# A change to a kernel

A Trainium2 kernel in raw Bass. Each change is traced through the code before it is run; then its result is given, and at the end why.

## The inputs

The reference program's inputs, by name, type and shape:

~~~text
x: float32 [8, 512, 256]
ctx_1024: float32 [8, 512, 256]
mask_Bx1xSxS2_ik1: int32 [8, 1, 512, 512]
L0_attn_ln_w: float32 [256]
L0_attn_ln_b: float32 [256]
L0_attn_in_proj_w: float32 [1288, 256]
L0_attn_conv_w: float32 [768, 4]
L0_attn_conv_b: float32 [768]
L0_attn_dt_bias: float32 [8]
L0_attn_A_log: float32 [8]
L0_attn_D: float32 [8]
L0_attn_norm_w: float32 [512]
L0_attn_out_proj_w: float32 [256, 512]
L0_xattn_adj: float32 [512, 512]
L0_xattn_Wq: float32 [256, 256]
L0_xattn_bq: float32 [256]
L0_xattn_Wk: float32 [256, 256]
L0_xattn_bk: float32 [256]
L0_xattn_Wv: float32 [256, 256]
L0_xattn_bv: float32 [256]
L0_xattn_Wo: float32 [256, 256]
L0_xattn_bo: float32 [256]
L0_ffn_tile_sigs: float32 [8, 32]
L0_ffn_W: float32 [8, 256, 256]
L0_ffn_b: float32 [8, 256]
~~~

## The kernel

This version passes the check below. Parts that the changes do not touch are left out, as marked.

~~~python
from contextlib import ExitStack
import numpy as np
import concourse.bass as bass
from concourse import mybir
F32 = mybir.dt.float32
F32R = mybir.dt.float32r
I32 = mybir.dt.int32
U32 = mybir.dt.uint32
ALU = mybir.AluOpType
ACT = mybir.ActivationFunctionType
AX = mybir.AxisListType
P = 128
B, S, E = 8, 512, 256
C = S // P
KE = E // P
DI, DS, NH, HD, DC = 512, 128, 8, 64, 4
KI = DI // P
CT = (DI + 2 * DS) // P
AH, AD = 16, 16
HG = 4
G = AH // HG
VW = 32
UNITS = C * AH
GROUPS = C * G
HP = AH // 2
PRE = 3
RING = 4
LAG = 3
PV = HG + LAG
OUT = AH + LAG
EVAC_DVE = (1, 5, 7, 11, 15)
NT = 8
PD = 32
EPS = 1e-5
MASKED = -1e30
SEG = 32
SEGS = S // SEG + NT
BLOCKS = SEGS * SEG // P
PAIRS = BLOCKS * B // 2
BUFS = 5
ROW = B * E
RT = dict(slot=P, first=NT, seg_at=S // SEG, seg=SEGS, before=NT * NT, block_at=BLOCKS - 1, blk=BLOCKS, blk_slot=BLOCKS, pos1=C)
CONV_ORDER = (4, 5, 0, 1, 2, 3)
ROUTE_B = B - 2
ONCE = {"cwb": 0, "prep": 0, "rload": ROUTE_B, "r0": ROUTE_B, "r1": ROUTE_B, "r2": ROUTE_B, "r3": ROUTE_B}
def conv_split(b):
    return ((4, 1), (5, 0, 2, 3)) if b == 0 else ((4, 0, 2, 3), (5, 1))
TICKS = 20
STAGES = {
# ... lines 50 to 88 left out
FIRST = {
# ... lines 90 to 130 left out
LEAD = 96
SLOTS = LEAD + B * UNITS + 16
def schedule():
    when = {e: [[] for _ in range(SLOTS)] for e in ("sp", "pe", "act", "dve", "pool")}
# ... lines 135 to 149 left out
WHEN = schedule()
M_BANKS = 2
S_BANKS = 3
M_TILES = {}
# ... lines 154 to 163 left out
def build(nc, t):
    ctx = ExitStack()
    with ctx:
        def sb(name, shape, dt=F32):
            return ctx.enter_context(nc.sbuf_tensor(name, shape, dt))
        def sem(name):
            return ctx.enter_context(nc.semaphore(name))
        q_d = nc.dram_tensor("q_d", (B, C, 2, E, P), F32, kind="Internal").ap()
        k_d = nc.dram_tensor("k_d", (B, 2, E, S), F32, kind="Internal").ap()
        x2_d = nc.dram_tensor("x2_d", (S, ROW), F32, kind="Internal").ap()
# ... lines 174 to 179 left out
        wz = sb("wz", [P, KE, DI])
        wdt = sb("wdt", [P, KE, NH])
        wout = sb("wout", [P, KI, E])
        wq, wk, wv, wo = (sb(n, [P, KE, E]) for n in ("wq", "wk", "wv", "wo"))
        lnw, lnb = sb("lnw", [P, KE]), sb("lnb", [P, KE])
        cw, cb = sb("cw", [P, CT, DC]), sb("cb", [P, CT])
        dtb, nega = sb("dtb", [P, C, NH]), sb("nega", [P, NH])
        alog = sb("alog", [P, NH])
        dsk = sb("dsk", [P, NH])
        nw = sb("nw", [P, KI])
        bq, bk = sb("bq", [P, KE]), sb("bk", [P, KE])
        bvb, bob = sb("bvb", [P, E]), sb("bob", [P, E])
        x_in = sb("x_in", [P, C, E])
        ctx_in = sb("ctx_in", [P, KE, S])
        st, mv, ve, rs = sb("st", [P, C, 6]), sb("mv", [P, C, 2]), sb("ve", [P, C, 2]), sb("rs", [P, C, 2])
        xnr = sb("xnr", [P, 2, C, E])
        xn, xr = xnr[:, 0, :, :], xnr[:, 1, :, :]
        x1, xq = sb("x1", [P, C, E]), xr
        xnT = sb("xnT", [P, KE, S])
        pre = sb("pre", [P, PRE, DC - 1 + S])
        xc = sb("xc", [P, CT, S])
        th, sq = sb("th", [P, 2, S]), sb("sq", [P, DI])
        zt, zs = sb("zt", [P, 2, DI]), sb("zs", [P, DI])
        dts = sb("dts", [P, 8, C, NH])
        dt, dA = sb("dt", [P, C, NH]), sb("dA", [P, C, NH])
        ecum = sb("ecum", [P, 2, C, NH])
        L = sb("L", [P, NH, P])
# ... lines 207 to 212 left out
        ygT = sb("ygT", [P, KI, P])
        tap = ygT
        state = sb("state", [P, NH, HD])
        sdec = state
        ss, se, rr = sb("ss", [P, 1]), sb("se", [P, 1]), sb("rr", [P, 1])
        st2, mv2, ve2, r2 = sb("st2", [P, 6]), sb("mv2", [P, 2]), sb("ve2", [P, 1]), sb("r2", [P, 1])
        kf = zt
        kp = sb("kp", [P, 2, KE, S], F32R)
        xqT, qf = sb("xqT", [P, KE, P]), sb("qf", [P, KE, P])
        qp = sb("qp", [P, 2, KE, P], F32R)
        vas = [sb(f"va_{i}", [P, C, AH, VW]) for i in range(2)]
        ams = [sb(f"am_{i}", [P, C, S]) for i in range(2)]
        q_st = sb("q_st", [P, 2, HP, P], F32R)
        k_st = sb("k_st", [P, HP, S], F32R)
        T = sb("T", [P, RING, S])
        nmx = sb("nmx", [P, RING])
        PT = sb("PT", [P, 2, HG, C, P])
        OTs = sb("OTs", [P, S])
        rden = sb("rden", [P, AH])
        On = sb("On", [P, 2, AH, AD])
        OnT = sb("OnT", [P, KE, P])
        row_of, expert_of = sb("row_of", [P, BLOCKS], I32), sb("expert_of", [P, BLOCKS], I32)
        seg_expert = sb("seg_expert", [1, SEGS], I32)
        flat = PT[:, :, :, :, :].rearrange("p o h k i -> p (o h k i)")
        rt = kp[:, :, :, :].rearrange("p o k s -> p (o k s)").bitcast(F32)[:, 528:528 + sum(RT.values())]
        w_f = flat[:, 0:KE * NT * E].rearrange("p (k t e) -> p k t e", k=KE, t=NT)
        x_f = [kp[:, :, :, :].rearrange("p o k s -> p (o k s)").bitcast(F32), xnr[:, :, :, :].rearrange("p o c e -> p (o c e)"),
               xc[:, :, :].rearrange("p c s -> p (c s)")[:, 0:ROW], vas[1][:, :, :, :].rearrange("p c h v -> p (c h v)"),
               T[:, :, :].rearrange("p r s -> p (r s)")]
        seg_w = [ap[:, :, :].rearrange("p c s -> p (c s)").rearrange("p (j k e) -> p j k e", j=P // SEG, k=KE) for ap in ams]
        b_f = vas[0][:, :, :, :].rearrange("p c h v -> p (c h v)")[:, 0:BLOCKS * E].rearrange("p (k e) -> p k e", e=E)
        n_f, t_f = zt, xnT
        small = ti[:, :, :].rearrange("p h d -> p (h d)").rearrange("p (b n) -> p b n", b=2)
        st_f, mv_f = small[:, :, 0:6 * B], small[:, :, 6 * B:8 * B]
        ve_f, r_f = small[:, :, 8 * B:9 * B], small[:, :, 9 * B:10 * B]
        pm = [ctx.enter_context(nc.psum_tensor(f"pm{i}", [P, 512], F32)) for i in range(M_BANKS)]
        ps = [ctx.enter_context(nc.psum_tensor(f"ps{i}", [P, 512], F32)) for i in range(S_BANKS)]
        pt = [ctx.enter_context(nc.psum_tensor(f"pt{i}", [P, 512], F32)) for i in range(2)]
        po = ctx.enter_context(nc.psum_tensor("po", [P, 512], F32))
        ident_in, ln_in, w_in, consts, kv_in, more_consts = (sem(n) for n in ("ident_in", "ln_in", "w_in", "consts", "kv_in", "more_consts"))
        m_full = [sem(f"m_full{k}") for k in range(M_BANKS)]
        m_read = [sem(f"m_read{k}") for k in range(M_BANKS)]
        setup = {n: sem(f"setup_{n}") for n in ("act", "dve", "pool", "scaled")}
        PER = dict(
            x_loaded=16, ctx_loaded=16, mask_loaded0=16, mask_loaded1=16, stats=C, mean_var=C, var_eps=2, rstd=1, normed=C, ln_x=C, residual=1,
            conv_pool=0, tap_product=0, conv_dve=0, tanh=CT, silu=CT, z_tanh=C, dt_step=12, dt_exp=1, dt_series=2, dt_ready=4, gram_masked=C, decay_mask=2 * C, L=2 * C,
            weights=C, x_dt=C, x_decayed=C - 1, x_D=C, y_inter=C - 1, y_gated=C, sumsq=C, meansq=C, gate_rstd=C, state_decayed=C - 2,
            stats2=C, mean_var2=C, var_eps2=C, rstd2=C, query_normed=C, x1_bias=C, k_high=2, k_low=2, q_biased=C, q_high=C, q_low=C,
            v_half=2, mask_bias=C, score_bias=16, k_out=16 * 4, q_out=16 * 4 * C,
            k_in0=16 * 8, k_in1=16 * 8, k_in2=16 * 8, k_in3=16 * 8, q_in0=16 * 16, q_in1=16 * 16, score=UNITS, row_max=UNITS, probs=UNITS, turned=UNITS, evac_act=C * (AH - len(EVAC_DVE)), evac_dve=C * len(EVAC_DVE),
            pv=GROUPS, sums_out=C, sums_turned=C, recip=C, heads_normed=C,
            x2_out0=16 * 2, x2_out1=16 * 2)
        sems = {n: sem(n) for n in PER}
        def at(name, b, k):
            return max(b * PER[name] + k, 0)
        def tile(name, b):
            return M_TILES.get((name, b), 0)
        def bank(name, b):
            return pm[tile(name, b) % M_BANKS]
        def full(name, b):
            return m_full[tile(name, b) % M_BANKS]
        def read(name, b):
            return m_read[tile(name, b) % M_BANKS]
        def latest(names, b):
            return max((n for n in names if (n, b) in M_TILES), key=lambda n: M_TILES[n, b], default=names[0])
        def full_at(name, b):
            return tile(name, b) // M_BANKS + 1 if b >= 0 else 0
        def read_at(name, b):
            return full_at(name, b)
        def free_at(name, b):
            return tile(name, b) // M_BANKS
# ... lines 284 to 295 left out
        LEFT, RIGHT, OH, ST = 0, 800, 960, 1000
        def column(ap, n):
            return ap[:, :], t[n].rearrange("(k p) -> p k", p=P)
        def matrix(ap, n):
            return ap[:, :, :], t[n].rearrange("(k p) n -> p k n", p=P)
        def row(ap, n):
            return ap, t[n].partition_broadcast(P)
# ... lines 303 to 310 left out
        def total(which):
            return 16 * sum(1 for _, s_ in sp_loads + act_loads + kv_loads + more_loads if s_ is which)
        def unit(u):
            return u // AH, u % AH
        def evac_by(u):
            return "evac_dve" if u % AH in EVAC_DVE else "evac_act"
        def evac_at(u):
            return u // AH * (len(EVAC_DVE) if u % AH in EVAC_DVE else AH - len(EVAC_DVE)) + sum(1 for w in range(u % AH + 1) if (w in EVAC_DVE) == (u % AH in EVAC_DVE))
        def mt_order(mt):
            return CONV_ORDER.index(mt)
        def conv_by(mt, b):
            return "conv_pool" if mt in conv_split(b)[0] else "conv_dve"
        def conv_nth(mt, b):
            e = mt not in conv_split(b)[0]
            return sum(len(conv_split(i)[e]) for i in range(b)) + conv_split(b)[e].index(mt)
        def taps_at(mt, b, taps):
            return DC * conv_nth(mt, b) + taps if b >= 0 else 0
        with nc.allow_non_contiguous_dma("vectors of weights, once"), nc.Block() as block:
            @block.sync
            def _(sp):
                def load_x(b):
                    sp.dma_start(x_in[:, :, :], t["x"][b * S:(b + 1) * S, :].rearrange("(c p) e -> p c e", p=P)).then_inc(sems["x_loaded"], 16)
                def load_ctx(b):
                    sp.dma_start(ctx_in[:, :, :], t["ctxT"][b * E:(b + 1) * E, :].rearrange("(k p) s -> p k s", p=P)).then_inc(sems["ctx_loaded"], 16)
                def load_mask(b):
                    sp.dma_start(ams[b % 2][:, :, :].bitcast(I32), t["mask"][b * S:(b + 1) * S, :].rearrange("(c p) s -> p c s", p=P)).then_inc(sems[f"mask_loaded{b % 2}"], 16)
                def k_in(b, g):
                    for r, hl in enumerate((0, 1, 0, 1)):
                        src = k_d[b, hl, g * HG * AD:(g + 1) * HG * AD, :].rearrange("(n h d) s -> h d n s", h=2, d=AD)
                        for h in range(2):
                            sp.dma_start(k_st[(4 * h + r) * AD:(4 * h + r + 1) * AD, HG // 2 * g:HG // 2 * (g + 1), :].bitcast(F32),
                                         src[h]).then_inc(sems[f"k_in{g}"], 16)
                def q_in(b, c):
                    for r, hl in enumerate((0, 0, 1, 1)):
                        src = q_d[b, c, hl].rearrange("(n h d) s -> h d n s", h=2, d=AD)
                        for h in range(2):
                            sp.dma_start(q_st[(4 * h + r) * AD:(4 * h + r + 1) * AD, c % 2, :, :].bitcast(F32), src[h]).then_inc(sems[f"q_in{c % 2}"], 16)
                load_x(0)
                for (dst, src), loaded in sp_loads:
                    sp.dma_start(dst, src).then_inc(loaded, 16)
                load_ctx(0)
                for (dst, src), loaded in kv_loads + more_loads:
                    sp.dma_start(dst, src).then_inc(loaded, 16)
                load_mask(0)
                load_mask(1)
                def m(stg, b):
                    k = stg[0]
                    if k == "ln2r" and b + 1 < B:
                        sp.wait_ge(sems["normed"], at("normed", b, C))
                        sp.wait_ge(sems["residual"], at("residual", b, 1))
                        load_x(b + 1)
                    if k == "rload":
                        sp.wait_ge(sems["k_out"], at("k_out", b, 16 * 4))
                        sp.dma_start(pos_e, t["pe"]).then_inc(route_loads, 16)
                        sp.dma_start(sig_e, t["sigs"]).then_inc(route_loads, 16)
                        sp.dma_start(rt, t["rt"]).then_inc(route_loads, 16)
                    if k == "mask" and b >= 2:
                        sp.wait_ge(sems["row_max"], at("row_max", b - 1, 0))
                        load_mask(b)
                    if k == "ksplit":
                        sp.wait_ge(sems["k_low"], at("k_low", b, 2))
                        sp.wait_ge(sems["k_high"], at("k_high", b, 2))
                        for hl in range(2):
                            for kt in range(KE):
                                sp.dma_start(k_d[b, hl, kt * P:(kt + 1) * P, :], kp[:, hl, kt, :].bitcast(F32)).then_inc(sems["k_out"], 16)
                    if stg == ("v", 1) and b + 1 < B:
                        last = latest([("k", 0), ("k", 1), ("v", 0), ("v", 1)], b)
                        sp.wait_ge(full(last, b), full_at(last, b))
                        load_ctx(b + 1)
                    if k == "qsplit":
                        c = stg[1]
                        sp.wait_ge(sems["q_low"], at("q_low", b, c + 1))
                        sp.wait_ge(sems["q_high"], at("q_high", b, c + 1))
                        for hl in range(2):
                            for kt in range(KE):
                                sp.dma_start(q_d[b, c, hl, kt * P:(kt + 1) * P, :], qp[:, hl, kt, :].bitcast(F32)).then_inc(sems["q_out"], 16)
                    if k == "kin":
                        g = stg[1]
                        sp.wait_ge(sems["k_out"], at("k_out", b, 16 * 4))
                        sp.wait_ge(sems["score"], at("score", b, -AH + HG * (g + 1)))
                        k_in(b, g)
                    if k == "qin":
                        c = stg[1]
                        sp.wait_ge(sems["q_out"], at("q_out", b, 16 * 4 * (c + 1)))
                        sp.wait_ge(sems["score"], at("score", b, AH * (c - 1)))
                        q_in(b, c)
                    if k == "op":
                        q = stg[1]
                        sp.wait_ge(read(stg, b), read_at(stg, b))
                        sp.dma_start(x2_d[q * P:(q + 1) * P, b * E:(b + 1) * E], x1[:, q, :]).then_inc(sems[f"x2_out{q % 2}"], 16)
                for s_ in range(SLOTS):
                    for stg, b in WHEN["sp"][s_]:
                        m(stg, b)
                sp.wait_ge(sems["pv"], at("pv", B, 0))
                sp.dma_start(w_f, t["w_f"].rearrange("(k p) t e -> p k t e", p=P)).then_inc(step["f_w"], 16)
                for i in range(BUFS):
                    sp.wait_ge(f_out[i], 16 * len(range(i, BLOCKS, BUFS)))
            @block.tensor
            def _(pe):
                def mm(out, lhsT, rhs, first, last):
                    return pe.matmul(out, lhsT, rhs, start=first, stop=last)
                def m(stg, b):
# ... lines 413 to 417 left out
                    if b == 0 and k == "cum":
                        pe.wait_ge(consts, total(consts))
                        pe.wait_ge(setup["dve"], 2)
                    if b == 0 and k in ("k", "v"):
                        pe.wait_ge(kv_in, total(kv_in))
                    if b == 0 and k == "z":
                        pe.wait_ge(more_consts, total(more_consts))
                    if b == 0 and k in ("seg", "x1", "q2"):
                        pe.wait_ge(setup["scaled"], 2 + KI)
                    if k == "lnT":
                        pe.wait_ge(sems["normed"], at("normed", b, C))
# ... lines 429 to 455 left out
                    if k == "cum":
                        pe.wait_ge(read(("cum",), b), free_at(("cum",), b))
                        pe.wait_ge(sems["dt_ready"], at("dt_ready", b, 4))
                        mm(bank(("cum",), b)[:, 0:C * NH], triu[:, :], dA[:, :, :].rearrange("p c h -> p (c h)"), True, True)
                        mm(bank(("cum",), b)[:, C * NH:2 * C * NH], ones[:, :], dA[:, :, :].rearrange("p c h -> p (c h)"), True, True).then_inc(full(("cum",), b), 1)
                    if k == "k":
                        pe.wait_ge(sems["ctx_loaded"], at("ctx_loaded", b, 16))
# ... lines 463 to 482 left out
                    if k == "gx":
# ... lines 484 to 487 left out
                        mm(bank(("gb", c), b)[:, 0:P], xc[:, 4, cs], xc[:, 5, cs], True, True)
                        pe.transpose(bank(("gb", c), b)[:, P:2 * P], xc[:, 4, cs], ident[:, :]).then_inc(full(("gb", c), b), 1)
                        pe.wait_ge(read(("xt", c), b), free_at(("xt", c), b))
                        for kt in range(KI):
                            ins = pe.transpose(bank(("xt", c), b)[:, kt * P:(kt + 1) * P], xc[:, kt, cs], ident[:, :])
                        ins.then_inc(full(("xt", c), b), 1)
                    if k == "inter":
                        c = stg[1]
                        if c:
                            pe.wait_ge(read(("inter", c), b), free_at(("inter", c), b))
                            pe.wait_ge(read(("state", c - 1), b), read_at(("state", c - 1), b))
                            mm(bank(("inter", c), b)[:, :], xc[:, 5, c * P:(c + 1) * P], state[:, :, :].rearrange("p h d -> p (h d)"), True, True).then_inc(full(("inter", c), b), 1)
                    if k == "intra":
                        c = stg[1]
# ... lines 502 to 507 left out
                    if k == "state":
                        c = stg[1]
                        if c < C - 1:
                            pe.wait_ge(read(("state", c), b), free_at(("state", c), b))
                            pe.wait_ge(sems["x_decayed"], at("x_decayed", b, c + 1))
                            pe.wait_ge(read(("gb", c), b), read_at(("gb", c), b))
                            mm(bank(("state", c), b)[:, :], Bt[:, :], xw[:, :, :].rearrange("p h d -> p (h d)"), True, True).then_inc(full(("state", c), b), 1)
                    if k == "o":
                        c = stg[1]
# ... lines 517 to 572 left out
                    if k == "op":
                        q = stg[1]
                        pe.wait_ge(read(stg, b), free_at(stg, b))
                        pe.wait_ge(read(("ot", q), b), read_at(("ot", q), b))
                        for kt in range(KE):
                            ins = mm(bank(stg, b)[:, 0:E], OnT[:, kt, :], wo[:, kt, :], kt == 0, kt == KE - 1)
                        ins.then_inc(full(stg, b), 1)
                def score(a, u):
                    qt, h = unit(u)
                    if h == 0:
                        pe.wait_ge(sems[f"q_in{qt % 2}"], at(f"q_in{qt % 2}", a, 16 * 8 * (qt // 2 + 1)))
                    if qt == 0 and h % HG == 0:
                        pe.wait_ge(sems[f"k_in{h // HG}"], at(f"k_in{h // HG}", a, 16 * 8))
                    pe.wait_ge(sems["row_max"], at("row_max", a, u + 1 - S_BANKS))
                    half = slice(h % 2 * P // 2, (h % 2 + 1) * P // 2)
                    pe.matmul(ps[(a * UNITS + u) % S_BANKS][:, :], q_st[half, qt % 2, h // 2, :], k_st[half, h // 2, :], start=True, stop=True,
                              tile_position=(h % 2 * P // 2, 0)).then_inc(sems["score"], 1)
                def turn(a, u):
                    pe.wait_ge(sems["probs"], at("probs", a, u + 1))
                    pe.wait_ge(sems[evac_by(u - 2)], at(evac_by(u - 2), a, evac_at(u - 2)))
                    for kt in range(C):
                        ins = pe.transpose(pt[u % 2][:, kt * P:(kt + 1) * P], T[:, u % RING, kt * P:(kt + 1) * P], ident[:, :])
                    ins.then_inc(sems["turned"], 1)
                def pv(a, n):
                    g = n % G
                    if n == 0:
                        pe.wait_ge(sems["v_half"], at("v_half", a, 2))
                        for j in range(2):
                            pe.wait_ge(read(("v", j), a), read_at(("v", j), a))
                    for u in range(HG * n, HG * (n + 1)):
                        if u == HG * (n + 1) - 1 or evac_by(u) != evac_by(HG * (n + 1) - 1):
                            pe.wait_ge(sems[evac_by(u)], at(evac_by(u), a, evac_at(u)))
                    if g == 0:
                        pe.wait_ge(sems["heads_normed"], at("heads_normed", a, n // G))
                    for kt in range(C):
                        for hh in range(HG):
                            ins = pe.matmul(po[VW * hh:VW * (hh + 1), g * P:(g + 1) * P], vas[a % 2][:, kt, g * HG + hh, :], PT[:, n % 2, hh, kt, :],
                                            start=(kt == 0), stop=(kt == C - 1), tile_position=(0, VW * hh), skip_group_check=True)
                    ins.then_inc(sems["pv"], 1)
                def turn_out(a, qt):
                    pe.wait_ge(sems["sums_out"], at("sums_out", a, qt + 1))
                    for g in range(G):
                        ins = pe.transpose(po[:, g * P:(g + 1) * P], OTs[:, g * P:(g + 1) * P], ident[:, :])
                    ins.then_inc(sems["sums_turned"], 1)
                for s_ in range(SLOTS):
                    a, u = divmod(s_ - LEAD, UNITS)
                    if 0 <= a < B and u % 2 == 0:
                        score(a, u)
                        score(a, u + 1)
                    a, v = divmod(s_ - LEAD - LAG, UNITS)
                    if 0 <= a < B:
                        turn(a, v)
                    a, v = divmod(s_ - LEAD - PV, UNITS)
                    if 0 <= a < B and v % HG == 0:
                        pv(a, v // HG)
# ... lines 628 to 653 left out
            def _(act):
                for (dst, src), loaded in act_loads:
                    act.dma_start(dst, src).then_inc(loaded, 16)
                def m(stg, b):
                    k = stg[0]
                    if b == 0 and k == "lnT":
                        act.wait_ge(ln_in, total(ln_in))
                    if b == 0 and k == "bc":
                        act.wait_ge(setup["dve"], 3)
                    if b == 0 and k == "k":
                        act.wait_ge(kv_in, total(kv_in))
                    if b == 0 and k == "q2":
                        act.wait_ge(setup["scaled"], 2 + KI)
                    if k == "lnT":
                        last = latest([("bc", i) for i in range(CT)] + [("z", c) for c in range(C)], b - 1)
# ... lines 669 to 672 left out
                    if k == "dt1":
                        act.wait_ge(sems["dt_step"], at("dt_step", b, 2))
                        act.activation(dts[:, 2, :, :], dts[:, 1, :, :], ACT.Exp, scale=-1.0).then_inc(sems["dt_exp"], 1)
                        if b == 0:
                            act.wait_ge(consts, total(consts))
                            act.activation(nega[:, :], alog[:, :], ACT.Exp).then_inc(setup["act"], 1)
                            act.wait_ge(setup["act"], 1)
                            act.mul(nega[:, :], nega[:, :], -1.0).then_inc(setup["act"], 1)
                    if k == "bc":
                        act.wait_ge(full(stg, b), full_at(stg, b))
                        i = mt_order(stg[1])
                        was, of = CONV_ORDER[i - PRE], b if i >= PRE else b - 1
                        if of >= 0:
                            act.wait_ge(sems[conv_by(was, of)], taps_at(was, of, DC))
                        act.copy(pre[:, i % PRE, DC - 1:], bank(stg, b)[:, :]).then_inc(read(stg, b), 1)
                    if k == "z":
                        act.wait_ge(full(stg, b), full_at(stg, b))
# ... lines 690 to 723 left out
                    if k == "gate":
                        c = stg[1]
                        if b == 0 and c == 0:
                            act.wait_ge(setup["scaled"], 2 + KI)
                        act.wait_ge(sems["meansq"], at("meansq", b, c))
                        act.wait_ge(sems["y_gated"], at("y_gated", b, c + 1))
# ... lines 730 to 746 left out
                    if k == "q2":
                        c = stg[1]
                        act.wait_ge(full(("q", c), b), full_at(("q", c), b))
                        act.wait_ge(sems["q_low"], at("q_low", b, c))
                        act.activation(qf[:, 0, :], bank(("q", c), b)[:, 0:P], ACT.Identity, bias=bq[:, 0:1], scale=AD ** -0.5).then_inc(sems["q_biased"], 1)
                        act.activation(qf[:, 1, :], bank(("q", c), b)[:, P:2 * P], ACT.Identity, bias=bq[:, 1:2], scale=AD ** -0.5).then_inc(read(("q", c), b), 1)
                    if k == "r0":
                        act.wait_ge(route_loads, 16 * 3)
# ... lines 755 to 763 left out
                def silu(b, mt):
                    act.wait_ge(sems[conv_by(mt, b)], taps_at(mt, b, DC))
                    act.wait_ge(sems["silu"], at("silu", b, mt_order(mt) - 1))
                    act.activation(th[:, mt_order(mt) % 2, :], xc[:, mt, :], ACT.Tanh).then_inc(sems["tanh"], 1)
                def evac(a, v):
                    n = v // HG
                    act.wait_ge(sems["turned"], at("turned", a, v + 1))
                    act.wait_ge(sems["pv"], at("pv", a, n - 1))
                    act.copy(PT[:, n % 2, v % HG, :, :].rearrange("p k i -> p (k i)"), pt[v % 2][:, :]).then_inc(sems["evac_act"], 1)
                def take_sums(a, qt):
                    act.wait_ge(sems["pv"], at("pv", a, G * (qt + 1)))
                    act.wait_ge(sems["sums_turned"], at("sums_turned", a, qt))
                    act.copy(OTs[:, :], po[:, :]).then_inc(sems["sums_out"], 1)
                def exp(a, u):
                    act.wait_ge(sems["row_max"], at("row_max", a, u + 1))
                    act.activation(T[:, u % RING, :], T[:, u % RING, :], ACT.Exp, bias=nmx[:, u % RING:u % RING + 1], scale=-1.0).then_inc(sems["probs"], 1)
# ... lines 780 to 791 left out
                def place(k):
                    act.wait_ge(step["f_product"], B // 2 * max(0, k - 1))
                    for j in range(P // SEG):
                        expert = act.value_load(seg_expert[0:1, P // SEG * k + j:P // SEG * k + j + 1], min_val=0, max_val=NT - 1)
                        act.copy(seg_w[k % 2][:, j, :, :], w_f[:, :, bass.ds(expert, 1), :].rearrange("p k o e -> p k (o e)")).then_inc(step["f_placed"], 1)
# ... lines 797 to 807 left out
            def route(dve, stg, b):
                def then(ins):
                    ins.then_inc(step["f_routed"], 1)
                    routed[0] += 1
                    dve.wait_ge(step["f_routed"], routed[0])
                def view(at_, *shape):
                    n = int(np.prod(shape))
                    ap = tmp[:, at_:at_ + n]
                    return ap.rearrange("p (a b) -> p a b", b=shape[-1]) if len(shape) == 2 else ap
                def over(ap, shape, axis):
                    letters = {1: "p (o a) -> p o a", 2: "p (a o) -> p a o"}[axis]
                    return ap.rearrange(letters, o=1).broadcast_to(shape)
# ... lines 820 to 834 left out
                if stg[0] == "r2":
# ... lines 836 to 840 left out
                    then(dve.tensor_tensor(before, over(segs, [P, NT, NT], 1), rcol["before"].rearrange("p (a b) -> p a b", b=NT), ALU.mult))
# ... lines 842 to 855 left out
                    then(dve.tensor_tensor(right, over(rcol["blk"], [P, C, BLOCKS], 1), over(block, [P, C, BLOCKS], 2), ALU.is_equal))
                    dve.tensor_tensor(right, right, over(rcol["pos1"], [P, C, BLOCKS], 2), ALU.mult).then_inc(step["f_tables"], 1)
                    seg_n, slot_n = view(ST + 280, SEGS, NT), view(ST + 480, BLOCKS, NT)
                    seg_f, slot_f = view(ST + 540, SEGS), view(ST + 570, BLOCKS)
# ... lines 860 to 862 left out
                    then(dve.tensor_copy(seg_expert[0:1, :], seg_f[0:1, :]))
                    then(dve.tensor_tensor(slot_n, over(ends, [P, BLOCKS, NT], 1), over(rcol["blk_slot"], [P, BLOCKS, NT], 2), ALU.is_le))
                    then(dve.tensor_reduce(slot_f, slot_n, AX.X, ALU.add))
                    then(dve.tensor_scalar(slot_f, slot_f, float(NT - 1), None, ALU.min))
                    then(dve.tensor_copy(expert_of[:, :], slot_f))
                if stg[0] == "r3":
                    held, empty = view(ST + 580, BLOCKS), view(ST + 590, BLOCKS)
                    then(dve.tensor_scalar(empty, product[:, 0:BLOCKS], 0.0, 1e6, ALU.is_equal, ALU.mult))
                    dve.scalar_tensor_tensor(held, product[:, 0:BLOCKS], -1.0, empty, ALU.add, ALU.add).then_inc(read(stg, b), 1)
                    dve.wait_ge(read(stg, b), read_at(stg, b))
                    dve.tensor_copy(row_of[:, :], held).then_inc(step["f_rows"], 1)
            @block.vector
            def _(dve):
                dve.memset(nhalf[:, :], -0.5).then_inc(setup["dve"], 1)
                dve.memset(ones[:, :], 1.0).then_inc(setup["dve"], 1)
                dve.memset(pre[:, :, 0:DC - 1], 0.0).then_inc(setup["dve"], 1)
                def m(stg, b):
                    k = stg[0]
                    if k == "cwb":
                        dve.wait_ge(consts, total(consts))
                        dve.tensor_scalar(cw[:, :, :], cw[:, :, :], 0.5, None, ALU.mult).then_inc(setup["dve"], 1)
                        dve.tensor_scalar(cb[:, :], cb[:, :], 0.5, None, ALU.mult).then_inc(setup["dve"], 1)
                    if k == "prep":
                        dve.wait_ge(more_consts, total(more_consts))
                        dve.tensor_scalar(bq[:, :], bq[:, :], AD ** -0.5, None, ALU.mult).then_inc(setup["scaled"], 1)
                        dve.tensor_copy(stril[:, :], sq[:, 0:P]).then_inc(setup["scaled"], 1)
                        for kt in range(KI):
                            dve.tensor_scalar(wout[:, kt, :], wout[:, kt, :], nw[:, kt:kt + 1], 0.5, ALU.mult, ALU.mult).then_inc(setup["scaled"], 1)
                    if k in ("r1", "r2", "r3"):
                        route(dve, stg, b)
                    if b == 0 and k == "v":
                        dve.wait_ge(kv_in, total(kv_in))
                        dve.wait_ge(setup["pool"], 4)
                    if b == 0 and k == "dt1":
                        dve.wait_ge(consts, total(consts))
                    if b == 0 and stg == ("dt2", 3):
                        dve.wait_ge(setup["act"], 2)
                    if b == 0 and k == "conv":
                        dve.wait_ge(setup["dve"], 5)
                    if k == "ln1":
                        dve.wait_ge(sems["x_loaded"], at("x_loaded", b, 16))
                        for c in range(C):
                            dve.bn_stats(st[:, c, :], x_in[:, c, :]).then_inc(sems["stats"], 1)
                        dve.wait_ge(sems["ln_x"], at("ln_x", b, 0))
                        for c in range(C):
# ... lines 908 to 912 left out
                    if k == "ln2":
# ... lines 914 to 916 left out
                        for c in range(C):
                            dve.tensor_scalar(xn[:, c, :], x_in[:, c, :], mv[:, c, 0:1], rs[:, c, 1:2], ALU.subtract, ALU.mult).then_inc(sems["normed"], 1)
                    if k == "ln2r":
                        if b:
                            dve.wait_ge(full(("xqT", C - 1), b - 1), full_at(("xqT", C - 1), b - 1))
                        for c in range(C):
                            dve.tensor_scalar(xr[:, c, :], x_in[:, c, :], mv[:, c, 0:1], rs[:, c, 0:1], ALU.subtract, ALU.mult).then_inc(sems["ln_x"], 1)
                    if k == "dt1":
                        dve.wait_ge(sems["dt_ready"], at("dt_ready", b, 0))
# ... lines 926 to 929 left out
                        def step(ins):
                            ins.then_inc(sems["dt_step"], 1)
# ... lines 932 to 972 left out
                    if k == "v":
                        j = stg[1]
                        dve.wait_ge(full(("v", j), b), full_at(("v", j), b))
                        if j == 0:
                            dve.wait_ge(sems["pv"], at("pv", b - 1, 0))
                        for i in range(2):
                            ins = dve.tensor_tensor(vas[b % 2][:, 2 * j + i, :, 0:AD], bank(("v", j), b)[:, i * E:(i + 1) * E].rearrange("p (h d) -> p h d", d=AD),
# ... lines 980 to 1018 left out
                    if k == "intra":
# ... lines 1020 to 1025 left out
                        src = ti if c else xD
                        dve.tensor_tensor(ti[:, :, :], v3(bank(("intra", c), b)[:, :]), src[:, :, :], ALU.add).then_inc(read(("intra", c), b), 1)
                    if k == "state":
                        if c < C - 1:
# ... lines 1030 to 1095 left out
                def conv(b, mt):
                    src = pre[:, mt_order(mt) % PRE, :]
                    last = latest([("gb", C - 1), ("xt", C - 1), ("inter", C - 1)], b - 1)
                    dve.wait_ge(full(last, b - 1), full_at(last, b - 1))
                    dve.wait_ge(read(("bc", mt), b), read_at(("bc", mt), b))
                    dve.tensor_scalar(xc[:, mt, :], src[:, 0:S], cw[:, mt, 0:1], cb[:, mt:mt + 1], ALU.mult, ALU.add).then_inc(sems["conv_dve"], 1)
                    for j in range(1, DC):
                        dve.wait_ge(sems["conv_dve"], taps_at(mt, b, j))
                        dve.scalar_tensor_tensor(xc[:, mt, :], src[:, j:j + S], cw[:, mt, j:j + 1], xc[:, mt, :], ALU.mult, ALU.add).then_inc(sems["conv_dve"], 1)
                def silu(b, mt):
                    i = mt_order(mt)
                    dve.wait_ge(sems["tanh"], at("tanh", b, i + 1))
                    dve.scalar_tensor_tensor(xc[:, mt, :], th[:, i % 2, :], 1.0, xc[:, mt, :], ALU.add, ALU.mult).then_inc(sems["silu"], 1)
                def take_max(a, u):
                    qt, h = unit(u)
                    if u == 0:
                        dve.wait_ge(sems["score_bias"], at("score_bias", a, 16))
                    dve.wait_ge(sems["turned"], at("turned", a, u + 1 - RING))
                    dve.wait_ge(sems["score"], at("score", a, u + 1))
                    dve.tensor_tensor_reduce(T[:, u % RING, :], ps[(a * UNITS + u) % S_BANKS][:, :], ams[a % 2][:, qt, :], -1.0, 3e38, ALU.add, ALU.min, nmx[:, u % RING:u % RING + 1]).then_inc(sems["row_max"], 1)
                def evac(a, v):
                    n = v // HG
                    dve.wait_ge(sems["turned"], at("turned", a, v + 1))
                    dve.wait_ge(sems["pv"], at("pv", a, n - 1))
                    dve.tensor_copy(PT[:, n % 2, v % HG, :, :].rearrange("p k i -> p (k i)"), pt[v % 2][:, :]).then_inc(sems["evac_dve"], 1)
                def norm_heads(a, qt):
                    dve.wait_ge(sems["sums_turned"], at("sums_turned", a, qt + 1))
                    if qt >= 2:
                        dve.wait_ge(full(("ot", qt - 2), a), full_at(("ot", qt - 2), a))
                    else:
                        dve.wait_ge(full(("ot", qt + 2), a - 1), full_at(("ot", qt + 2), a - 1))
                    po3 = po[:, :].rearrange("p (h v) -> p h v", h=AH)
                    dve.reciprocal(rden[:, :], po3[:, :, AD]).then_inc(sems["recip"], 1)
                    dve.wait_ge(sems["recip"], at("recip", a, qt + 1))
                    dve.tensor_tensor(On[:, qt % 2, :, :], po3[:, :, 0:AD], rden[:, :].rearrange("p (h o) -> p h o", o=1).broadcast_to([P, AH, AD]),
                                      ALU.mult).then_inc(sems["heads_normed"], 1)
# ... lines 1132 to 1143 left out
                def stats(k, rows):
                    if rows[0] == 0:
                        dve.wait_ge(f_in[k % BUFS], 16 * (k // BUFS + 1))
                        dve.wait_ge(step["f_normed"], B * max(0, k - 1))
                    for j in rows:
                        dve.bn_stats(st_f[:, k % 2, 6 * j:6 * (j + 1)], x_f[k % BUFS][:, j * E:(j + 1) * E]).then_inc(step["f_stats"], 1)
                    for j in rows:
                        dve.wait_ge(step["f_stats"], B * k + j + 1)
                        dve.bn_aggr(mv_f[:, k % 2, 2 * j:2 * j + 2], st_f[:, k % 2, 6 * j:6 * (j + 1)]).then_inc(step["f_mean_var"], 1)
                    if rows[-1] == B - 1:
                        dve.wait_ge(step["f_mean_var"], B * (k + 1))
                        dve.tensor_scalar(ve_f[:, k % 2, :].rearrange("p (j o) -> p j o", o=1), mv_f[:, k % 2, :].rearrange("p (j o) -> p j o", o=2)[:, :, 1:2], EPS, None, ALU.add).then_inc(step["f_var_eps"], 1)
                stats(0, range(B))
                for m_ in range(PAIRS + 2):
                    k, n = m_ // (B // 2), m_ % (B // 2)
                    if m_ < PAIRS:
                        dve.wait_ge(step["f_rstd"], k + 1)
                        dve.wait_ge(step["f_turned"], max(0, m_ - 1))
                        for j in (2 * n, 2 * n + 1):
                            dve.tensor_scalar(n_f[:, m_ % 2, j % 2 * E:(j % 2 + 1) * E], x_f[k % BUFS][:, j * E:(j + 1) * E], mv_f[:, k % 2, 2 * j:2 * j + 1], r_f[:, k % 2, j:j + 1],
                                              ALU.subtract, ALU.mult).then_inc(step["f_normed"], 1)
                        if k + 1 < BLOCKS:
                            stats(k + 1, (2 * n, 2 * n + 1))
                    if m_ >= 2:
                        w = m_ - 2
                        dve.wait_ge(step["f_biased"], w + 1)
                        dve.wait_ge(step["f_product"], w + 1)
                        two = x_f[w // (B // 2) % BUFS][:, w % (B // 2) * 2 * E:(w % (B // 2) + 1) * 2 * E]
                        dve.tensor_tensor(two, ps[w % 2][:, :], two, ALU.add).then_inc(step["f_sum"], 1)
            @block.gpsimd
            def _(pool):
                for i in range(2):
                    pool.memset(vas[i][:, :, :, :], 0.0).then_inc(setup["pool"], 1)
                    pool.wait_ge(setup["pool"], 2 * i + 1)
                    pool.memset(vas[i][:, :, :, AD:AD + 1], 1.0).then_inc(setup["pool"], 1)
                def conv(b, mt):
                    src, n = pre[:, mt_order(mt) % PRE, :], conv_nth(mt, b)
                    if b == 0:
                        pool.wait_ge(setup["dve"], 5)
                    last = latest([("gb", C - 1), ("xt", C - 1), ("inter", C - 1)], b - 1)
                    pool.wait_ge(full(last, b - 1), full_at(last, b - 1))
                    pool.wait_ge(full(("out", C - 1), b - 1), full_at(("out", C - 1), b - 1))
                    pool.wait_ge(read(("bc", mt), b), read_at(("bc", mt), b))
                    pool.tensor_scalar(xc[:, mt, :], src[:, 0:S], cw[:, mt, 0:1], cb[:, mt:mt + 1], ALU.mult, ALU.add).then_inc(sems["conv_pool"], 1)
                    for j in range(1, DC):
                        pool.wait_ge(sems["conv_pool"], DC * n + j if j > 1 else DC * n)
                        pool.tensor_scalar(tap[:, :, :].rearrange("p k i -> p (k i)"), src[:, j:j + S], cw[:, mt, j:j + 1], 0.0, ALU.mult, ALU.add).then_inc(sems["tap_product"], 1)
                        pool.wait_ge(sems["conv_pool"], DC * n + j)
                        pool.wait_ge(sems["tap_product"], (DC - 1) * n + j)
                        pool.tensor_tensor(xc[:, mt, :], xc[:, mt, :], tap[:, :, :].rearrange("p k i -> p (k i)"), ALU.add).then_inc(sems["conv_pool"], 1)
                def m(stg, b):
                    k = stg[0]
# ... lines 1196 to 1200 left out
                    if k == "ln2r":
                        pool.wait_ge(sems["ln_x"], at("ln_x", b, C))
                        pool.tensor_tensor(xr[:, :, :], x_in[:, :, :], xr[:, :, :], ALU.add).then_inc(sems["residual"], 1)
                    if k == "conv":
                        conv(b, stg[1])
# ... lines 1206 to 1256 left out
                        pool.tensor_tensor(r2[:, :], ve2[:, :], nhalf[:, 0:1], ALU.pow).then_inc(sems["rstd2"], 1)
                    if k == "xq":
                        c = stg[1]
                        pool.wait_ge(sems["query_normed"], at("query_normed", b, c + 1))
                        pool.tensor_tensor(x1[:, c, :], x1[:, c, :], bob[:, :], ALU.add).then_inc(sems["x1_bias"], 1)
                for s_ in range(SLOTS):
                    for stg, b in WHEN["pool"][s_]:
                        m(stg, b)
                def gather(k):
                    pool.indirect_dma_start(x_f[k % BUFS], None, x2_d, bass.IndirectOffsetOnAxis(row_of[:, k:k + 1].bitcast(U32), 0),
                                            bounds_check=S - 1, oob_is_err=False).then_inc(f_in[k % BUFS], 16)
                pool.wait_ge(step["f_rows"], 1)
                pool.wait_ge(sems["pv"], at("pv", B - 1, 0))
                for k in range(BLOCKS):
                    pool.indirect_dma_start(b_f[:, k, :], None, t["b_f"], bass.IndirectOffsetOnAxis(expert_of[:, k:k + 1].bitcast(U32), 0),
                                            bounds_check=NT - 1, oob_is_err=False).then_inc(step["f_b"], 16)
                pool.wait_ge(sems["x2_out0"], at("x2_out0", B, 0))
                pool.wait_ge(sems["x2_out1"], at("x2_out1", B, 0))
                for k in range(BUFS):
                    gather(k)
                pool.wait_ge(step["f_b"], 16 * BLOCKS)
                def rstd(k):
                    pool.wait_ge(step["f_var_eps"], k + 1)
                    pool.tensor_tensor(r_f[:, k % 2, :], ve_f[:, k % 2, :], nhalf[:, 0:B], ALU.pow).then_inc(step["f_rstd"], 1)
                def scatter(k):
                    pool.wait_ge(step["f_sum"], B // 2 * (k + 1))
                    pool.indirect_dma_start(t["out"], bass.IndirectOffsetOnAxis(row_of[:, k:k + 1].bitcast(U32), 0), x_f[k % BUFS], None,
                                            bounds_check=S - 1, oob_is_err=False).then_inc(f_out[k % BUFS], 16)
                rstd(0)
                for m_ in range(PAIRS):
                    k, n = m_ // (B // 2), m_ % (B // 2)
                    pool.wait_ge(step["f_normed"], 2 * (m_ + 1))
                    rows = x_f[k % BUFS][:, 2 * n * E:2 * (n + 1) * E].rearrange("p (b e) -> p b e", e=E)
                    pool.tensor_tensor(rows, rows, b_f[:, k, :].rearrange("p (o e) -> p o e", o=1).broadcast_to([P, 2, E]), ALU.add).then_inc(step["f_biased"], 1)
                    if n == 1 and k:
                        scatter(k - 1)
# ... lines 1293 to 1299 left out
def _positions():
    div = np.exp(np.arange(0, PD, 2, dtype=np.float32) * np.float32(-np.log(10000.0) / PD))
    ang = np.arange(S, dtype=np.float32)[:, None] * div
    pe = np.zeros((S, PD), np.float32)
    pe[:, 0::2], pe[:, 1::2] = np.sin(ang), np.cos(ang)
    return pe
def _route_table():
    p, t_ = np.arange(P), np.arange(NT)
    rows = dict(slot=np.arange(P), first=NT - t_, seg_at=SEG * np.arange(S // SEG), seg=np.arange(SEGS), before=(t_[None, :] < t_[:, None]).reshape(-1),
                block_at=P * np.arange(1, BLOCKS), blk=np.arange(BLOCKS), blk_slot=(P * np.arange(BLOCKS)[None, :] + p[:, None]) // SEG,
                pos1=P * np.arange(C)[None, :] + p[:, None] + 1)
    return np.concatenate([np.broadcast_to(rows[k], (P, w)) for k, w in RT.items()], 1).astype(np.float32)
def _arrays(x, ctx_1024, mask_Bx1xSxS2_ik1, **w):
    def lay(a):
        return np.ascontiguousarray(np.asarray(a))
# ... lines 1315 to 1330 left out
def kernel(**inputs):
    import concourse.bacc as bacc
    from concourse.bass_utils import run_bass_kernel_spmd
    nc = bacc.Bacc("TRN2", target_bir_lowering=False, num_devices=1)
    arrays = {f"in_{k}": v for k, v in _arrays(**inputs).items()}
    t = {k[3:]: nc.dram_tensor(k, v.shape, mybir.dt.from_np(v.dtype), kind="ExternalInput").ap() for k, v in arrays.items()}
    t["out"] = nc.dram_tensor("out", (S, ROW), F32, kind="ExternalOutput").ap()
    build(nc, t)
    r = run_bass_kernel_spmd(nc, [arrays], core_ids=[0])
    return np.ascontiguousarray(r.results[0]["out"].reshape(S, B, E).transpose(1, 0, 2))
~~~

## The check

Each version is built for the chip and then run in the instruction-level simulator with its race detector on. The run must end, and the outputs must be finite and agree with the reference within bounds. A version can fail by a data race, a semaphore race, a deadlock, NaN or inf, wrong values, a read of memory that it has not written, or a refusal by the build. The simulator fills memory that was never written with NaN and refuses most reads of bytes that still belong to an earlier tile.

## Change 1, to the kernel above

~~~diff
--- before.py
+++ after.py
@@ -19,7 +19,8 @@
 AH, AD = 16, 16
 HG = 4
 G = AH // HG
-VW = 32
+VW = 17
+VT = 32
 UNITS = C * AH
 GROUPS = C * G
 HP = AH // 2
@@ -189,8 +190,9 @@
         nw = sb("nw", [P, KI])
         bq, bk = sb("bq", [P, KE]), sb("bk", [P, KE])
         bvb, bob = sb("bvb", [P, E]), sb("bob", [P, E])
-        x_in = sb("x_in", [P, C, E])
-        ctx_in = sb("ctx_in", [P, KE, S])
+        xio = sb("xio", [P, 2, C * E])
+        x_in = xio[:, 0, :].rearrange("p (c e) -> p c e", c=C)
+        ctx_in = xio[:, 1, :].rearrange("p (k s) -> p k s", k=KE)
         st, mv, ve, rs = sb("st", [P, C, 6]), sb("mv", [P, C, 2]), sb("ve", [P, C, 2]), sb("rs", [P, C, 2])
         xnr = sb("xnr", [P, 2, C, E])
         xn, xr = xnr[:, 0, :, :], xnr[:, 1, :, :]
@@ -222,7 +224,7 @@
         qp = sb("qp", [P, 2, KE, P], F32R)
         vas = [sb(f"va_{i}", [P, C, AH, VW]) for i in range(2)]
         ams = [sb(f"am_{i}", [P, C, S]) for i in range(2)]
-        q_st = sb("q_st", [P, 2, HP, P], F32R)
+        q_st = sb("q_st", [P, 2, AH, P], F32R)
         k_st = sb("k_st", [P, HP, S], F32R)
         T = sb("T", [P, RING, S])
         nmx = sb("nmx", [P, RING])
@@ -237,10 +239,10 @@
         rt = kp[:, :, :, :].rearrange("p o k s -> p (o k s)").bitcast(F32)[:, 528:528 + sum(RT.values())]
         w_f = flat[:, 0:KE * NT * E].rearrange("p (k t e) -> p k t e", k=KE, t=NT)
         x_f = [kp[:, :, :, :].rearrange("p o k s -> p (o k s)").bitcast(F32), xnr[:, :, :, :].rearrange("p o c e -> p (o c e)"),
-               xc[:, :, :].rearrange("p c s -> p (c s)")[:, 0:ROW], vas[1][:, :, :, :].rearrange("p c h v -> p (c h v)"),
+               xc[:, :, :].rearrange("p c s -> p (c s)")[:, 0:ROW], xio[:, :, :].rearrange("p i n -> p (i n)"),
                T[:, :, :].rearrange("p r s -> p (r s)")]
         seg_w = [ap[:, :, :].rearrange("p c s -> p (c s)").rearrange("p (j k e) -> p j k e", j=P // SEG, k=KE) for ap in ams]
-        b_f = vas[0][:, :, :, :].rearrange("p c h v -> p (c h v)")[:, 0:BLOCKS * E].rearrange("p (k e) -> p k e", e=E)
+        b_f = pre[:, :, :].rearrange("p n s -> p (n s)")[:, 0:BLOCKS * E].rearrange("p (k e) -> p k e", e=E)
         n_f, t_f = zt, xnT
         small = ti[:, :, :].rearrange("p h d -> p (h d)").rearrange("p (b n) -> p b n", b=2)
         st_f, mv_f = small[:, :, 0:6 * B], small[:, :, 6 * B:8 * B]
@@ -252,7 +254,7 @@
         ident_in, ln_in, w_in, consts, kv_in, more_consts = (sem(n) for n in ("ident_in", "ln_in", "w_in", "consts", "kv_in", "more_consts"))
         m_full = [sem(f"m_full{k}") for k in range(M_BANKS)]
         m_read = [sem(f"m_read{k}") for k in range(M_BANKS)]
-        setup = {n: sem(f"setup_{n}") for n in ("act", "dve", "pool", "scaled")}
+        setup = {n: sem(f"setup_{n}") for n in ("act", "dve", "pool", "scaled", "zeros", "sums")}
         PER = dict(
             x_loaded=16, ctx_loaded=16, mask_loaded0=16, mask_loaded1=16, stats=C, mean_var=C, var_eps=2, rstd=1, normed=C, ln_x=C, residual=1,
             conv_pool=0, tap_product=0, conv_dve=0, tanh=CT, silu=CT, z_tanh=C, dt_step=12, dt_exp=1, dt_series=2, dt_ready=4, gram_masked=C, decay_mask=2 * C, L=2 * C,
@@ -344,7 +346,7 @@
                     for r, hl in enumerate((0, 0, 1, 1)):
                         src = q_d[b, c, hl].rearrange("(n h d) s -> h d n s", h=2, d=AD)
                         for h in range(2):
-                            sp.dma_start(q_st[(4 * h + r) * AD:(4 * h + r + 1) * AD, c % 2, :, :].bitcast(F32), src[h]).then_inc(sems[f"q_in{c % 2}"], 16)
+                            sp.dma_start(q_st[(4 * h + r) * AD:(4 * h + r + 1) * AD, c % 2, :, :].rearrange("p (n h) i -> p h n i", h=2)[:, h, :, :].bitcast(F32), src[h]).then_inc(sems[f"q_in{c % 2}"], 16)
                 load_x(0)
                 for (dst, src), loaded in sp_loads:
                     sp.dma_start(dst, src).then_inc(loaded, 16)
@@ -584,9 +586,9 @@
                     if qt == 0 and h % HG == 0:
                         pe.wait_ge(sems[f"k_in{h // HG}"], at(f"k_in{h // HG}", a, 16 * 8))
                     pe.wait_ge(sems["row_max"], at("row_max", a, u + 1 - S_BANKS))
-                    half = slice(h % 2 * P // 2, (h % 2 + 1) * P // 2)
-                    pe.matmul(ps[(a * UNITS + u) % S_BANKS][:, :], q_st[half, qt % 2, h // 2, :], k_st[half, h // 2, :], start=True, stop=True,
-                              tile_position=(h % 2 * P // 2, 0)).then_inc(sems["score"], 1)
+                    if a == 0 and u == 0:
+                        pe.wait_ge(setup["zeros"], 4)
+                    mm(ps[(a * UNITS + u) % S_BANKS][:, :], q_st[:, qt % 2, h, :], k_st[:, h // 2, :], True, True).then_inc(sems["score"], 1)
                 def turn(a, u):
                     pe.wait_ge(sems["probs"], at("probs", a, u + 1))
                     pe.wait_ge(sems[evac_by(u - 2)], at(evac_by(u - 2), a, evac_at(u - 2)))
@@ -595,6 +597,8 @@
                     ins.then_inc(sems["turned"], 1)
                 def pv(a, n):
                     g = n % G
+                    if a == 0 and n == 0:
+                        pe.wait_ge(setup["sums"], 1)
                     if n == 0:
                         pe.wait_ge(sems["v_half"], at("v_half", a, 2))
                         for j in range(2):
@@ -606,8 +610,8 @@
                         pe.wait_ge(sems["heads_normed"], at("heads_normed", a, n // G))
                     for kt in range(C):
                         for hh in range(HG):
-                            ins = pe.matmul(po[VW * hh:VW * (hh + 1), g * P:(g + 1) * P], vas[a % 2][:, kt, g * HG + hh, :], PT[:, n % 2, hh, kt, :],
-                                            start=(kt == 0), stop=(kt == C - 1), tile_position=(0, VW * hh), skip_group_check=True)
+                            ins = pe.matmul(po[VT * hh:VT * hh + VW, g * P:(g + 1) * P], vas[a % 2][:, kt, g * HG + hh, :], PT[:, n % 2, hh, kt, :],
+                                            start=(kt == 0), stop=(kt == C - 1), tile_position=(0, VT * hh), skip_group_check=True)
                     ins.then_inc(sems["pv"], 1)
                 def turn_out(a, qt):
                     pe.wait_ge(sems["sums_out"], at("sums_out", a, qt + 1))
@@ -876,6 +880,7 @@
                 dve.memset(nhalf[:, :], -0.5).then_inc(setup["dve"], 1)
                 dve.memset(ones[:, :], 1.0).then_inc(setup["dve"], 1)
                 dve.memset(pre[:, :, 0:DC - 1], 0.0).then_inc(setup["dve"], 1)
+                dve.memset(po[:, :], 0.0).then_inc(setup["sums"], 1)
                 def m(stg, b):
                     k = stg[0]
                     if k == "cwb":
@@ -1176,6 +1181,9 @@
                     pool.memset(vas[i][:, :, :, :], 0.0).then_inc(setup["pool"], 1)
                     pool.wait_ge(setup["pool"], 2 * i + 1)
                     pool.memset(vas[i][:, :, :, AD:AD + 1], 1.0).then_inc(setup["pool"], 1)
+                for i in range(2):
+                    for h in range(2):
+                        pool.memset(q_st[(1 - h) * P // 2:(2 - h) * P // 2, i, :, :].rearrange("p (n h) q -> p h n q", h=2)[:, h, :, :].bitcast(F32), 0.0).then_inc(setup["zeros"], 1)
                 def conv(b, mt):
                     src, n = pre[:, mt_order(mt) % PRE, :], conv_nth(mt, b)
                     if b == 0:
@@ -1266,7 +1274,8 @@
                     pool.indirect_dma_start(x_f[k % BUFS], None, x2_d, bass.IndirectOffsetOnAxis(row_of[:, k:k + 1].bitcast(U32), 0),
                                             bounds_check=S - 1, oob_is_err=False).then_inc(f_in[k % BUFS], 16)
                 pool.wait_ge(step["f_rows"], 1)
-                pool.wait_ge(sems["pv"], at("pv", B - 1, 0))
+                pool.wait_ge(sems["conv_dve"], DC * sum(len(conv_split(b)[1]) for b in range(B)))
+                pool.wait_ge(sems["conv_pool"], DC * sum(len(conv_split(b)[0]) for b in range(B)))
                 for k in range(BLOCKS):
                     pool.indirect_dma_start(b_f[:, k, :], None, t["b_f"], bass.IndirectOffsetOnAxis(expert_of[:, k:k + 1].bitcast(U32), 0),
                                             bounds_check=NT - 1, oob_is_err=False).then_inc(step["f_b"], 16)
~~~

### Trace

1. The hunks, in order.
- `VW = 17`, new `VT = 32`: `vas` shrinks to [P, 4, 16, 17].
- `x_in` and `ctx_in` become the halves of a new `xio` [P, 2, 1024].
- `q_st` grows to [P, 2, 16, 128].
- `x_f[3]` moves from `vas[1]` to `xio`.
- `b_f` moves from `vas[0]` to `pre`.
- New semaphores `setup["zeros"]`, `setup["sums"]`.
- `q_in` writes parity h of dim 2 of `q_st`.
- `score` contracts over 128 partitions, without `tile_position`; it waits `zeros >= 4`.
- `pv` waits `sums >= 1` and writes 17 rows at `VT * hh` of `po`.
- VectorE memsets `po`.
- GpSimd memsets four blocks of `q_st`.
- The GpSimd tail drops the `pv` wait and gains two conv waits.

2. Space and shapes. `q_st` goes from 8192 to 16384 bytes, +8192. Each `vas` goes from 8192 to 4352 bytes, -7680 for the two. `xio` is 8192 bytes, as `x_in` plus `ctx_in` were. Net +512 bytes; the total cannot be formed. `KE * S` = 1024 = `C * E`, so both halves fit, and `xio` flat is 2048 = `ROW`. `BLOCKS` = 24 * 32 / 128 = 6, so `b_f` needs 1536 of the 3 * 515 = 1545 columns of `pre`.

3. Is every byte of `q_st` written once before `score` reads it? `q_in` with h = 0 writes partitions 0..63 at even indices 2n; h = 1 writes 64..127 at odd indices. The memset with h = 0 covers `(1 - h) * P // 2` = 64 to 128 at even indices; h = 1 covers 0..64 at odd. The two sets are disjoint and together complete, for both i. Four increments meet `pe.wait_ge(setup["zeros"], 4)`. DMA rows are 128 contiguous elements, and the memset is fp32 in SBUF starting at partition 0 or 64, both legal.

4. Values of `score`. Head h reads index h = 2(h // 2) + h % 2: for h = 0, data on 0..63 and zeros above; for h = 15, zeros below and data on 64..127. The other half of `k_st[:, h // 2, :]` holds the partner head, multiplied by zero. `k_in` loads both halves under `k_in{g}`, 8 DMAs, waited at `16 * 8`. The refill waits `score >= -AH + HG * (g + 1)`, which covers both heads of each pair. The product is unchanged and finite.

5. `po` with 17 rows per quadrant. Rows 17..31 of each quadrant are no longer written by `pv`, yet `act.copy(OTs[:, :], po[:, :])` reads them. The memset to 0.0 supplies them first, ordered through `sums`, then `pv`, then `take_sums`. From qt = 1 those rows hold the finite output of `turn_out`; after the next transpose they land in columns v = 17..31 of `po3`, with 512 / 16 = 32 per head. `norm_heads` reads only `po3[:, :, AD]` and `0:AD`. Each group begins with `start=(kt == 0)` in its own quadrant, so stale data is overwritten on the 17 rows used. `vas[..., AD:AD + 1]` is column 16 of 17, in range. An fp32 VectorE write to PSUM is legal.

6. `b_f` in `pre`, against the convolution. Readers of `pre` are the two `conv` functions. `conv_split` gives (2, 4) tiles for b = 0 and (4, 2) for b = 1..7. VectorE: 4 * (4 + 14) = 72, and each tile increments `conv_dve` 1 + 3 = 4 times. GpSimd: 4 * (2 + 28) = 120, also 4 per tile; its `tap_product` reads of `src` are waited before each add. Both totals are reached, so no hang. The writer `act.copy(pre[...])` precedes each conv through `read(("bc", mt), b)`. Later uses of `pre` in left-out lines are not visible. The dropped `pv` wait guarded `vas[0]`, which no gather touches now.

7. `x_f[3]` in `xio`: is `gather(3)` ordered after the last users of `x_in` and `ctx_in`? The tail waits `x2_out0` and `x2_out1` at 8 * 32 = 256, every store of batch 7. The store for q = 3 waits `read(("op", 3), 7)`, behind `full(("op", 3), 7)` on TensorE, where the k and v matmuls reading `ctx_in` stand earlier. The Trainium skill, page "TensorE: Matmul & The Clock Gate", states that matmuls finish in program order; `pv` also waits `read(("v", j), a)`, and scores wait `k_in`, behind `k_low`. The `x_in` readers `normed`, `ln_x` and `residual` feed `x1`, which those stores read; the linking waits are partly left out. The printed chain shows no gap.

8. Did the dropped `pv` wait also guard the other gathers? `at("pv", B - 1, 0)` = 112 covers batches up to 6 only. The waits at 256 follow batch 7's last `op`, which lies behind all its `pv` groups. `T`, `kp`, `xnr` and `xc` stay covered by the stronger wait.

9. What else went with the tiling of `score`? The slot loop issues `score(a, u)` and `score(a, u + 1)` together, into banks (a * 64 + u) % 3: 0 and 1, then 2 and 0, and at u = 62 of a = 7, 510 % 3 = 0 and 1. `row_max >= u + 1 - S_BANKS` frees each bank: u = 3 waits for 1, the read of bank 0 by unit 0. These waits are unchanged, and full-array matmuls remove the row-tile concern.

10. Neighbours of the added instructions. The `po` memset follows three memsets to other tensors. Does anything reach `po` before the first `pv`? `take_sums(0, 0)` waits `pv >= 4`, `turn_out` waits `sums_out`, `norm_heads` waits `sums_turned`; all follow the `sums` wait. Lines 628 to 653 and the stage code are left out, and printed stages use `pm` banks. On GpSimd the four memsets write disjoint bytes; they interleave with the `q_in` DMAs in 512-byte runs without sharing a byte, so no order between them is needed. Each new semaphore has one incrementing engine and is waited at its full count, 4 and 1.

11. Dtype. `q_st` is F32R and is zeroed through `.bitcast(F32)`, then read as an F32R operand; the DMA writes the same form of bytes. Zero is exact in either type. Whether the builder checks how an F32R operand was produced by an engine, the Trainium skill does not say; no printed line shows a refusal.

12. Weighing. No fault follows from the printed lines. The open risks, in the order they would be met: a build refusal over the 512 extra bytes or the memset through a bitcast, then an unordered pair hidden in left-out lines around `pre` or `xio`. The riskiest new access is the read of `po` rows 17..31 by `take_sums`, closed by `dve.memset(po[:, :], 0.0)` with `pe.wait_ge(setup["sums"], 1)`; next is the full-partition read of `q_st`, closed by `pe.wait_ge(setup["zeros"], 4)`. The version is expected to pass.

Verdict before the run: it passes the check (chance of passing: 77 in 100).

### Result

The version failed with a data race.

~~~text
RaceCondition: Serialization hazard (Pool instruction with Q7 core 4 writing SBUF partitions 64-79 then Pool instruction with Q7 core 0 writing SBUF partitions 64-79): the earlier instruction is Pool instruction #8 and engine Pool is only synchronized with Pool instructions through #7 when the current instruction issues; two Q7 cores both reading, or both writing, the same 16 SBUF partitions at the same time can corrupt data and hang the Pool engine (seen on trn2 hardware). Make the Pool engine wait for the earlier instruction's completion before it issues the current one.
Earlier instruction:
I-20683 :  PL Memset wait:S[setup_pool]>=3 out=[dt.float32@va_1_set+16:[[1088, 128], [17, 64]]] mode=Const constant=1065353216  update:S[setup_pool]++1
Current instruction:
I-20684 :  PL Memset out=[dt.float32@q_st_set+262144:[[4096, 64], [256, 8], [1, 128]]] mode=Const constant=0  update:S[setup_zeros]++1
~~~

## Trying a fix

The message sets earlier Pool instruction #8, the memset of ones into `va_1` behind `setup_pool>=3`, against the first memset of `q_st`. The wait for 3 counts the zero fill of `va_1`, so Pool is synchronized only through #7. The ones start at partition 0: core 4 writes 64-79. The added memset has h = 0 and starts at `(1 - h) * P // 2` = 64, so core 0 writes 64-79. Step 10 of the trace looked at bytes only. Pool must wait for `setup["pool"]` at 4 first. The slip recurs after the loop: the next full-partition Pool instruction likely starts without waiting for these memsets, so Pool must also wait for `setup["zeros"]` at 4. Among themselves the four always pair cores 0..3 with the same partitions.

~~~diff
--- before.py
+++ after.py
@@ -1182,7 +1182,9 @@
                     pool.wait_ge(setup["pool"], 2 * i + 1)
                     pool.memset(vas[i][:, :, :, AD:AD + 1], 1.0).then_inc(setup["pool"], 1)
+                pool.wait_ge(setup["pool"], 4)
                 for i in range(2):
                     for h in range(2):
                         pool.memset(q_st[(1 - h) * P // 2:(2 - h) * P // 2, i, :, :].rearrange("p (n h) q -> p h n q", h=2)[:, h, :, :].bitcast(F32), 0.0).then_inc(setup["zeros"], 1)
+                pool.wait_ge(setup["zeros"], 4)
                 def conv(b, mt):
                     src, n = pre[:, mt_order(mt) % PRE, :], conv_nth(mt, b)
~~~

Four increments of `setup["pool"]` and four of `setup["zeros"]` stand before their waits on the same engine, so both complete without a deadlock. The first closes the reported pair, the second the pair with whatever full-partition instruction follows. No space or value changes. The remaining risk is a later fault that this early stop hid, around `pre`, `xio` or `po`, where some lines are left out; the printed waits there look sufficient, so a pass is likely. Chance of passing: 84 in 100.

The patched version passed the check.

The run confirms the patch in the simulator; the patched version was not run on a chip. Waiting for `setup["pool"]` at 4 cures the reported fault. The wait for `setup["zeros"]` at 4 rests on a likely successor in left-out lines, as its "likely" admits, and no run tested it alone. Among the four memsets, cores 0..3 do not always take the same partitions, as the try says: they take 64..127 with `h = 0` and 0..63 with `h = 1`. Each partition still has the same core in all of them that write it, so they need no wait among themselves. The patch keeps the whole change and gives up only the overlap of the `q_st` memsets with the Pool instructions before and after them.

## Why change 1 failed

Two Q7 cores must not both write, or both read, the same 16 partitions at once, even in different tensors; the message states this. The Trainium skill, "GPSIMD Engine Reference", says consecutive Pool instructions are no barrier between cores. Before the change, the printed Pool compute instructions all spanned 128 partitions from 0, so each core kept its own.

On trn2 such a meeting has been seen to corrupt data and hang the engine; whether it happens depends on timing.

The trace in hindsight. Step 10 compared the new memsets with each other and with the `q_in` DMAs: "On GpSimd the four memsets write disjoint bytes". It never visited the Pool instruction just before them, and took disjoint bytes to need no order.

Step 3 saw the deciding fact, "starting at partition 0 or 64, both legal", and treated it only as operand legality. The skill's warning about Q7 cores was not consulted.

Step 12, "No fault follows from the printed lines", is therefore false. The counts 512, 72, 120, 256, 112 and 510 hold on recount. The runs showed no second fault; the extra bytes and the bitcast memset remain in the patched version, which passed.

To carry over. When a change adds a GpSimd compute instruction or moves the start partition of one, compare the partition ranges of its operands with those of the Pool compute instructions around it, before and after, whatever tensors they read or write. Where two reads or two writes overlap from different start partitions, check for a completion wait between the instructions.
